# A change to a kernel

A Trainium2 kernel in raw Bass. Each change is traced through the code before it is run; then its result is given, and at the end why.

## The inputs

From the reference program:

~~~python
kernel_name = 'mk_adaln_ffn_d1_seqx_r4_6548fc'
_drawn_inputs = setup_inputs
def setup_inputs(seed: int=0):
    np.random.seed(seed)
    _w = jnp.asarray
    def _rec_inputs():
        import jax
        import jax.numpy as jnp
        _rk = jax.random.key(seed)
        x = -0.000125 + 0.9999 * jax.random.normal(jax.random.fold_in(_rk, 1), (2, 1024, 256), jnp.float32)
        _lenS = 1024 - jax.random.randint(jax.random.fold_in(_rk, 7), (2,), 0, max(1, 1024 // 4) + 1, jnp.int32)
        _lenS2 = 1024 - jax.random.randint(jax.random.fold_in(_rk, 8), (2,), 0, max(1, 1024 // 4) + 1, jnp.int32)
        cond_512 = 0.00782532 + 1.00527 * jax.random.normal(jax.random.fold_in(_rk, 11), (2, 128), jnp.float32)
        return (x, cond_512)
    x, cond_512 = _rec_inputs()
    def _L0_cond_setup():
        import jax, jax.numpy as jnp
        import numpy as np
        IN_DIM = 256
        OUT_DIM = 256
        MU_DIM = 128
        K = 30
        key = jax.random.key(seed)
        k1, k2, k3, k4, k5 = jax.random.split(key, 5)
        B, S = (16, 512)
        x = jax.random.normal(k1, (B, S, IN_DIM), dtype=jnp.float32)
        mu = jax.random.normal(k2, (B, MU_DIM), dtype=jnp.float32)
        W_dec = jax.random.normal(k3, (MU_DIM, (IN_DIM + 1) * K), dtype=jnp.float32) / np.sqrt(MU_DIM)
        b_dec = jax.random.normal(k4, ((IN_DIM + 1) * K,), dtype=jnp.float32) * 0.01
        V = jax.random.normal(k5, (K, OUT_DIM), dtype=jnp.float32) / np.sqrt(K)
        return {'x': x, 'mu': mu, 'W_dec': W_dec, 'b_dec': b_dec, 'V': V}
    _L0_cond_all = _L0_cond_setup()
    _L0_cond_in = {k: v for k, v in _L0_cond_all.items() if k in ('W_dec', 'b_dec', 'V')}
    del _L0_cond_all
    def _L0_ffn_setup():
        import jax, jax.numpy as jnp
        import numpy as np
        E = 8
        K = 2
        D = 256
        H = 256
        B, T = (2, 256)
        key = jax.random.key(seed)
        ks = jax.random.split(key, 6)
        s = 0.02
        return {'x': jax.random.normal(ks[0], (B, T, D), dtype=jnp.float32), 'gate_w': jax.random.normal(ks[1], (E, D), dtype=jnp.float32) * s, 'lb_bias': jnp.zeros((E,), dtype=jnp.float32), 'w1': jax.random.normal(ks[2], (E, H, D), dtype=jnp.float32) * s, 'w2': jax.random.normal(ks[3], (E, D, H), dtype=jnp.float32) * s, 'cfc': jax.random.normal(ks[4], (H, D), dtype=jnp.float32) * s, 'cproj': jax.random.normal(ks[5], (D, H), dtype=jnp.float32) * s}
    _L0_ffn_all = _L0_ffn_setup()
    _L0_ffn_in = {k: v for k, v in _L0_ffn_all.items() if k in ('gate_w', 'lb_bias', 'w1', 'w2', 'cfc', 'cproj')}
    del _L0_ffn_all
    return {'x': x, 'cond_512': cond_512, 'L0_cond_W_dec': _L0_cond_in['W_dec'], 'L0_cond_b_dec': _L0_cond_in['b_dec'], 'L0_cond_V': _L0_cond_in['V'], 'L0_ffn_gate_w': _L0_ffn_in['gate_w'], 'L0_ffn_lb_bias': _L0_ffn_in['lb_bias'], 'L0_ffn_w1': _L0_ffn_in['w1'], 'L0_ffn_w2': _L0_ffn_in['w2'], 'L0_ffn_cfc': _L0_ffn_in['cfc'], 'L0_ffn_cproj': _L0_ffn_in['cproj']}
def setup_inputs(seed=0):
    import zlib
    import numpy as np
    out = dict(_drawn_inputs(seed))
    spreads = {'L0_ffn_lb_bias': (0.0, 0.294)}
    factors = {'L0_cond_b_dec': 2.934}
    for name, (base, spread) in spreads.items():
        noise = np.random.default_rng([zlib.crc32(name.encode()), seed]).standard_normal(out[name].shape)
        drawn = base * np.exp(spread * noise) if base else spread * noise
        out[name] = jnp.asarray(drawn.astype(out[name].dtype))
    for name, factor in factors.items():
        out[name] = (out[name] * factor).astype(out[name].dtype)
    return out
~~~

## The kernel

This version passes the check below. Parts that the changes do not touch are left out, as marked.

~~~python
from contextlib import ExitStack
import concourse.bass as bass
from concourse import mybir
F32 = mybir.dt.float32
BF16 = mybir.dt.bfloat16
F16 = mybir.dt.float16
I32 = mybir.dt.int32
ALU = mybir.AluOpType
ACT = mybir.ActivationFunctionType
X_AXIS = mybir.AxisListType.X
P = 128
BATCH, SEQ, D = 2, 1024, 256
N = BATCH * SEQ
E, H = 8, 256
MU, RANK = 128, 30
KD = D // P
CH = 512
NC = N // CH
CT = CH // P
J = N // P
LANE = 32
PIECES = 4
BLOCK_GROUP = (0, 1, 1, 2)
GROUPS = 3
G_J = [[j for j in range(J) if BLOCK_GROUP[j // NC] == g] for g in range(GROUPS)]
G_TILES = [(2 * len(js) * P + E * (P - 1)) // P for js in G_J]
G_T0 = [sum(G_TILES[:g]) for g in range(GROUPS)]
G_BLOCK = [BLOCK_GROUP.index(g) for g in range(GROUPS)]
NT = sum(G_TILES)
NP = -(-NT // 2)
NTA = G_TILES[0]
NX = NT - NTA
QUAD = 4
XQ = []
for _g in range(GROUPS):
    for _i in range(0, G_TILES[_g], QUAD):
        XQ.append((_g, G_T0[_g] + _i, min(QUAD, G_TILES[_g] - _i)))
NQA = -(-NTA // QUAD)
NXQ = len(XQ)
QUAD_OF = [next(q for q, (g, t0, n) in enumerate(XQ) if t0 <= t < t0 + n) for t in range(NT)]
WK = 4
WG = -(-RANK // WK)
MUZ = 2 * LANE - 1
YRING = 4
HRING = 3
SHARED_RING = 5
VWR = 2
VG = E // VWR
WA_LANES = (0, 0, 0, 1)
WB_LANES = (2, 1, 1)
LOAD_AT = {3: 1, 8: 2}
COMBINE_AT = 15
SHARED_ORDER = (2, 3, 4, 5, 0, 1, 6, 7)
BIG = 3.0e38
_WIDTHS = [("mu", BATCH), ("b_dec", KD * LANE + 1), ("merge", BATCH * LANE), ("spread", P), ("VT32", KD * LANE),
           ("gate", KD * E), ("chunk", NC), ("lb", E), ("rank_score", E), ("VT", KD * P), ("ident", P), ("tile_no", NT)]
# ... lines 57 to 60 left out
PACK = _at
MU_END = COL["mu"][1]
EARLY = COL["rank_score"][1]
F16_TRI, F16_ONES, F16_PACK = 0, P, 2 * P
def build_moe(nc, small, small16, wdec, xT, xrows, w1, w2, out):
    sorted_dram = [None] + [nc.dram_tensor(f"t_sorted{g}", (G_TILES[g] * P, PIECES * LANE), BF16, kind="Internal").ap()
                            for g in range(1, GROUPS)]
    y_dram = [nc.dram_tensor(f"expert_rows{g}", (G_TILES[g] * P, D), F32, kind="Internal").ap() for g in range(GROUPS)]
    vw_dram = nc.dram_tensor("vw_pieces", (3, VG, LANE, VWR * H), BF16, kind="Internal").ap()
    with ExitStack() as ctx:
        def sb(name, shape, dt=F32):
            return ctx.enter_context(nc.sbuf_tensor(name, shape, dt))
        def sem(name):
            return ctx.enter_context(nc.semaphore(name))
# ... lines 75 to 80 left out
        w1_sb = sb("w1_sb", [P, E + 1, KD * H])
        w2_shared = sb("w2_shared", [P, KD * D])
        fin = sb("fin", [P, J, 2, D])
        vw = sb("vw_shared", [P, H])
# ... lines 85 to 92 left out
        t_sb = sb("t_sb", [P, CH])
        t16 = sb("t_pieces", [P, J, PIECES, LANE], BF16)
        xs = sb("xs", [P, NX, PIECES * LANE], BF16)
        xt = sb("xt", [P, NT * P], BF16)
# ... lines 97 to 118 left out
        hs = xt_in[:, :, :, :, :].rearrange("p t k c n -> p (t k c n)").rearrange("p (m n) -> p m n", m=KD)
        acc = w1_sb[:, 0:E, :].rearrange("p e h -> p (e h)").rearrange("p (j d) -> p j d", d=D)
# ... lines 121 to 124 left out
        def col(name, rows=P):
            return pack[0:rows, COL[name][0]:COL[name][1]]
# ... lines 127 to 132 left out
        z_ps = ctx.enter_context(nc.psum_tensor("z_ps", [P, QUAD, 512], F32))
        y_ps = ctx.enter_context(nc.psum_tensor("y_ps", [P, 2, 512], F32))
        route_ps = ctx.enter_context(nc.psum_tensor("route_ps", [P, 512], F32))
        sh_ps = ctx.enter_context(nc.psum_tensor("sh_ps", [P, 512], F32))
# ... lines 137 to 141 left out
        shared_vw_ps = y_ps[:, 1, 0:H]
# ... lines 143 to 150 left out
        shared_w1_loaded = sem("shared_w1_loaded")
        shared_w2_loaded = sem("shared_w2_loaded")
# ... lines 153 to 155 left out
        xrows_loaded = sem("xrows_loaded")
# ... lines 157 to 159 left out
        xs_loaded = [sem(f"xs_loaded{q}") for q in range(NXQ)]
# ... lines 161 to 169 left out
        shared_vw_done = sem("shared_vw_done")
        vw_done = sem("vw_done")
        sh1_done = sem("sh1_done")
# ... lines 173 to 179 left out
        t_even = sem("t_even")
# ... lines 181 to 188 left out
        shared_vw_copied = sem("shared_vw_copied")
# ... lines 190 to 194 left out
        sh_relu = sem("sh_relu")
        sh_square = sem("sh_square")
# ... lines 197 to 202 left out
        ub_ready = sem("ub_ready")
        t_odd = sem("t_odd")
        mu_ready = sem("mu_ready")
        biased_ready = sem("biased_ready")
# ... lines 207 to 211 left out
        weights_ready = sem("weights_ready")
        acc_ready = sem("acc_ready")
        half_ready = sem("half_ready")
        sum_ready = sem("sum_ready")
        out_ready = sem("out_ready")
        def shared_ps(i):
            return z_ps[:, i % SHARED_RING - 1, :] if i % SHARED_RING else sh_ps[:, :]
        def tiles_of_pair(n):
            return min(2, NT - 2 * n)
        def group_of(tile):
            return max(g for g in range(GROUPS) if G_T0[g] <= tile)
        def writes_of(n):
            tiles = range(2 * n, 2 * n + tiles_of_pair(n))
            parts = []
            for g in range(GROUPS):
                mine = [t for t in tiles if group_of(t) == g]
                if mine:
                    parts.append((g, mine[0] - G_T0[g], mine[0] - 2 * n, len(mine)))
            return parts
        def writes_before(n, r):
            return sum(len(writes_of(m)) for m in range(r, n, YRING))
        def hs_cols(j):
            t, c = divmod(j, NC)
            return slice(c * CH + t * P, c * CH + t * P + P)
        block = ctx.enter_context(nc.Block())
        @block.sync
        def _(sp):
            sp.dma_start(pack[:, 0:MU_END], small[:, 0:MU_END]).then_inc(mu_loaded, 16)
            for n in range(WG):
                g = WG - 1 - n
                lo, hi = g * WK * (D + 1), min((g + 1) * WK, RANK) * (D + 1)
                sp.dma_start(wreg[:, lo:hi], wdec[:, lo:hi]).then_inc(wdec_loaded[n], 16)
                if n == 3:
                    sp.dma_start(pack[:, MU_END:EARLY], small[:, MU_END:EARLY]).then_inc(small_loaded, 16)
            for t in range(CT):
                sp.dma_start(xt_in[:, t, :, :, :].rearrange("p k c n -> p (k c n)"), xT[t]).then_inc(x_loaded[t], 16)
            sp.dma_start(pack[:, EARLY:PACK], small[:, EARLY:PACK]).then_inc(consts_loaded, 16)
            sp.dma_start(w1_sb[:, E, :], w1[:, E, :]).then_inc(shared_w1_loaded, 16)
            sp.dma_start(pack16[:, :], small16).then_inc(small16_loaded, 16)
            for r in range(VWR):
                sp.dma_start(w1_sb[:, r * VG:(r + 1) * VG, :], w1[:, r * VG:(r + 1) * VG, :]).then_inc(w1_loaded[r], 16)
            def write_pieces(i):
                sp.dma_start(vw_dram[i].rearrange("g k x -> (g k) x"), wp[:, i, :]).then_inc(vw_written[i], 16)
            def load_pieces(i):
                sp.wait_ge(vw_written[i], 16)
                for table, lanes in ((wa, WA_LANES), (wb, WB_LANES)):
                    for at_, piece in enumerate(lanes):
                        if piece == i:
                            sp.dma_start(table[at_ * LANE:(at_ + 1) * LANE, :, :].rearrange("k (g r) h -> k g (r h)", r=VWR),
                                         vw_dram[i].rearrange("g k x -> k g x")).then_inc(w_loaded, 16)
            sp.wait_ge(vw_hi, 1)
            write_pieces(0)
            sp.wait_ge(vw_mid, 1)
            write_pieces(1)
            sp.wait_ge(vw_lo, 1)
            write_pieces(2)
            for i in range(3):
                load_pieces(i)
            sp.dma_start(acc[:, :, :], xrows).then_inc(xrows_loaded, 16)
            sp.dma_start(w2_shared[:, :], w2[:, E, :]).then_inc(shared_w2_loaded, 16)
            def load_sorted(g):
                sp.wait_ge(scattered[g], 16 * 2 * len(G_J[g]))
                for q, (gq, t0, n) in enumerate(XQ):
                    if gq == g:
                        a = t0 - G_T0[g]
                        sp.dma_start(xt[:, t0 * P:(t0 + n) * P], sorted_dram[g][a * P:(a + n) * P, :], transpose=True)\
                            .then_inc(xs_loaded[q], 16)
            def write_y(n):
                sp.wait_ge(y_copied, n + 1)
                for g, first, at_, count in writes_of(n):
                    sp.dma_start(y_dram[g][first * P:(first + count) * P, :].rearrange("(t p) d -> p t d", p=P),
                                 y_sb[:, n % YRING, at_:at_ + count, :]).then_inc(y_written[n % YRING], 16)
            def write_out(j):
                if j in G_J[0]:
                    sp.wait_ge(acc_ready, SHARED_ORDER.index(j // 2) + 1)
                else:
                    sp.wait_ge(out_ready, (G_J[1] + G_J[2]).index(j) + 1)
                t, c = divmod(j, NC)
                row = c * CH + t * P
                sp.dma_start(out[row:row + P, :], fin[:, j, 1, :]).then_inc(out_written, 16)
            for n in range(NP):
                write_y(n)
                if n in LOAD_AT:
                    load_sorted(LOAD_AT[n])
            for j in G_J[1] + G_J[0] + G_J[2]:
                write_out(j)
            sp.wait_ge(out_written, 16 * J)
        @block.gpsimd
        def _(pool):
            nc.gpsimd.iota(iota[:, :], [[1, NTA * P]], base=0, channel_multiplier=0,
                           allow_small_or_imprecise_dtypes=True).then_inc(iota_ready, 1)
            nc.gpsimd.memset(xs[:, :, :].bitcast(F32), 0.0).then_inc(xs_zero, 1)
            pool.wait_ge(x_loaded[CT - 1], 16)
            pool.wait_ge(xs_zero, 1)
            for g in range(1, GROUPS):
                a = G_T0[g] - NTA
                pool.dma_start(sorted_dram[g].rearrange("(p t) k -> p t k", p=P), xs[:, a:a + G_TILES[g], :]).then_inc(cleared, 16)
            pool.wait_ge(decoded, WG)
            pool.dma_start(w2_in, w2[:, 0:E, :]).then_inc(w2_loaded, 16)
            pool.wait_ge(t_rest_ready, 1)
            pool.wait_ge(t_mid_copied, 1)
            nc.gpsimd.tensor_tensor(t16[:, :, 2, :], t_rest.rearrange("p (j k) -> p j k", k=LANE),
                                    t16[:, :, 1, :], ALU.subtract).then_inc(t_lo_ready, 1)
            pool.wait_ge(t_lo_ready, 1)
            pool.wait_ge(t_hi2_copied, 1)
            pool.wait_ge(cleared, 16 * (GROUPS - 1))
            pool.wait_ge(slots_ready, 1)
            for g in range(1, GROUPS):
                for j in G_J[g]:
                    for c in range(2):
                        nc.gpsimd.indirect_dma_start(
                            out=sorted_dram[g],
                            out_offset=bass.IndirectOffsetOnAxis(ap=slot_i[:, c, j:j + 1], axis=0),
                            in_=t16[:, j, :, :].rearrange("p i k -> p (i k)"), in_offset=None,
                        ).then_inc(scattered[g], 16)
            for g in range(GROUPS):
                last_pair = (G_T0[g] + G_TILES[g] - 1) // 2
                for r in range(YRING):
                    pool.wait_ge(y_written[r], 16 * writes_before(last_pair + 1, r))
                for j in G_J[g]:
                    for c in range(2):
                        nc.gpsimd.indirect_dma_start(
                            out=fin[:, j, c, :], out_offset=None, in_=y_dram[g],
                            in_offset=bass.IndirectOffsetOnAxis(ap=slot_i[:, c, j:j + 1], axis=0),
                        ).then_inc(fin_loaded[j], 16)
        @block.tensor
        def _(pe):
            mm = nc.tensor.matmul
            def vg_product():
                pe.wait_ge(small_loaded, 16)
                vt32 = col("VT32").rearrange("p (k l) -> p k l", k=KD)
                for k in range(KD):
                    for c in range(NC):
                        last = mm(vg_ps[c * LANE:(c + 1) * LANE, :], vt32[:, k, :], gate_w[:, k, :],
                                  start=(k == 0), stop=(k == KD - 1))
                last.then_inc(vg_done, 1)
# ... lines 348 to 363 left out
            for k in range(KD):
                mm(u_ps[:, k * BATCH * LANE:(k + 1) * BATCH * LANE], ut_sb[:, k * P:(k + 1) * P], col("merge"),
                          start=True, stop=True)
            mm(ub_ps, col("spread"), ut_sb[:, D:D + 1], start=True, stop=True).then_inc(u_done, 1)
            def t_product(t):
                pe.wait_ge(x_loaded[t], 16)
                for k in range(KD):
                    for c in range(NC):
                        last = mm(z_ps[c * LANE:(c + 1) * LANE, t, 0:P], u_sb[:, k, c * CH // SEQ, :],
                                  xt_in[:, t, k, c, :], start=(k == 0), stop=(k == KD - 1))
                last.then_inc(t_done, 1)
            def logits(t):
                if t % 2:
                    pe.wait_ge(t_odd, t // 2 + 1)
                else:
                    pe.wait_ge(t_even, t // 2 + 1)
                mm(route_ps[:, t * NC * E:(t + 1) * NC * E], t_sb[:, t * P:(t + 1) * P],
                   vg[:, :, :].rearrange("p c e -> p (c e)"), start=True, stop=True).then_inc(logits_done, 1)
            pe.wait_ge(u_ready, 1)
            pe.wait_ge(vg_ready, 1)
# ... lines 384 to 394 left out
            last.then_inc(rows_done, 1)
            def shared_vw():
                pe.wait_ge(ub_ready, 1)
                for k in range(KD):
                    last = mm(shared_vw_ps, vt[:, k, :], w1_sb[:, E, k * H:(k + 1) * H],
                              start=(k == 0), stop=(k == KD - 1))
                last.then_inc(shared_vw_done, 1)
            def expert_vw(r):
                vt32 = col("VT32").rearrange("p (k l) -> p k l", k=KD)
                for k in range(KD):
                    for g in range(VG):
                        last = mm(vw_ps[g * LANE:(g + 1) * LANE, r * H:(r + 1) * H], vt32[:, k, :],
                                  w1_sb[:, r * VG + g, k * H:(k + 1) * H], start=(k == 0), stop=(k == KD - 1))
                last.then_inc(vw_done, 1)
            def shared_first(m):
                if m == 0:
                    pe.wait_ge(t_odd, CT // 2)
                    pe.wait_ge(shared_vw_copied, 1)
                for c in range(NC):
                    if m:
                        pe.wait_ge(sh_relu, c + 1)
                    lane = slice(c * LANE, (c + 1) * LANE)
                    mm(z_ps[:, c, :], vw[lane, m * P:(m + 1) * P], t_sb[lane, :], start=True, stop=True)\
                        .then_inc(sh1_done, 1)
            def shared_second(i):
                n = SHARED_ORDER[i]
                if i == 0:
                    pe.wait_ge(shared_w2_loaded, 16)
                    pe.wait_ge(sh_square, KD * NC)
                    pe.wait_ge(h_squared, NP)
                if i >= SHARED_RING:
                    pe.wait_ge(acc_ready, i - SHARED_RING + 1)
                for t in range(2):
                    j = 2 * n + t
                    for k in range(KD):
                        last = mm(shared_ps(i)[:, t * D:(t + 1) * D], hs[:, k, hs_cols(j)],
                                  w2_shared[:, k * D:(k + 1) * D], start=(k == 0), stop=(k == KD - 1))
                last.then_inc(sh2_done, 1)
            pe.wait_ge(shared_w1_loaded, 16)
            shared_vw()
            shared_first(0)
            pe.wait_ge(w1_loaded[0], 16)
            expert_vw(0)
            pe.wait_ge(small16_loaded, 16)
            pe.wait_ge(t_rest_ready, 1)
            pe.wait_ge(t_hi2_copied, 1)
            pe.wait_ge(mask_ready, 1)
            for b in range(CT):
                js = G_J[BLOCK_GROUP[b]]
                for j in js:
                    last = mm(totals_ps[:, b * E:(b + 1) * E], ones, mask16[:, j, :], start=(j == js[0]), stop=(j == js[-1]))
            last.then_inc(totals_done, 1)
            pe.wait_ge(sigmoid_done, 1)
            cnt = route_ps[:, 0:J * E]
            mm(cnt, tri, mask16[:, :, :].rearrange("p j e -> p (j e)"), start=True, stop=False)
            for g in range(GROUPS):
                end = G_J[g][-1] + 1
                for j in G_J[g][:-1]:
                    later = end - 1 - j
                    last = mm(route_ps[:, (j + 1) * E:end * E].rearrange("p (j e) -> p j e", e=E), ones,
                              mask16[:, j:j + 1, :].to_broadcast([P, later, E]), start=False,
                              stop=(g == GROUPS - 1 and later == 1))
            last.then_inc(counts_done, 1)
            pe.wait_ge(w1_loaded[1], 16)
            expert_vw(1)
            shared_first(1)
            pe.wait_ge(t_lo_ready, 1)
            for i in range(2 * NC):
                pe.wait_ge(hot_ready, i + 1)
                c, j = i % 2, i // 2
                for b in range(NQA):
                    if i == 0:
                        pe.wait_ge(sh_relu, NC + b + 1)
                    w = XQ[b][2] * P
                    last = mm(z_ps[:, b, 0:w], t16[:, j, :, :].rearrange("p i k -> p (i k)"),
                              hot[:, i % 2, b * QUAD * P:b * QUAD * P + w], start=(i == 0), stop=(i == 2 * NC - 1))
                    if i == 2 * NC - 1:
# ... lines 472 to 475 left out
            def load_owners(q):
                n = min(QUAD, NT - q * QUAD)
                at_ = q % 2 * QUAD
                pe.reg_load(owner_regs[at_:at_ + n], owner[0:1, q * QUAD:q * QUAD + n])
            def owner_of(tile):
                return pe.snap(owner_regs[tile % (2 * QUAD)], min_val=0, max_val=E - 1)
            def first_layer(n):
                if n == 0:
                    pe.wait_ge(w_loaded, 16 * (len(WA_LANES) + len(WB_LANES)))
                if n < 2:
                    pe.wait_ge(xt_copied, 2 * n + 2)
                else:
                    for q in sorted({QUAD_OF[2 * n], QUAD_OF[2 * n + tiles_of_pair(n) - 1]}):
                        if q >= NQA:
                            pe.wait_ge(xs_loaded[q], 16)
                    pe.wait_ge(h_squared, n - 1)
                for t in range(tiles_of_pair(n)):
                    tile = 2 * n + t
                    e = owner_of(tile)
                    for m in range(KD):
                        at_ = z_ps[:, n % 2 * 2 + t, m * P:(m + 1) * P]
                        mm(at_, wa[:, bass.ds(e, 1), m * P:(m + 1) * P].rearrange("p a h -> p (a h)"),
                           xt[:, tile * P:(tile + 1) * P], start=True, stop=False)
                        rows = len(WB_LANES) * LANE
                        last = mm(at_, wb[0:rows, bass.ds(e, 1), m * P:(m + 1) * P].rearrange("p a h -> p (a h)"),
                                  xt[0:rows, tile * P:(tile + 1) * P], start=False, stop=True)
                last.then_inc(z_done, 1)
            def second_layer(n):
                pe.wait_ge(h_squared, n + 1)
                if n < 2:
                    pe.wait_ge(vw_lo, 1)
                else:
                    pe.wait_ge(y_copied, n - 1)
                for t in range(tiles_of_pair(n)):
                    e = owner_of(2 * n + t)
                    for k in range(KD):
                        last = mm(y_ps[:, n % 2, t * D:(t + 1) * D], squares[:, n % HRING, t, k * P:(k + 1) * P],
                                  w2_in[:, bass.ds(e, 1), k * D:(k + 1) * D].rearrange("p a d -> p (a d)"),
                                  start=(k == 0), stop=(k == KD - 1))
                last.then_inc(y_done, 1)
            pe.wait_ge(owners_ready, 1)
            load_owners(0)
            first_layer(0)
            first_layer(1)
            pe.wait_ge(w2_loaded, 16)
            for n in range(NP):
                if n % 2 == 0 and (n + 2) * 2 < NT:
                    load_owners((n + 2) // 2)
                if n + 2 < NP:
                    first_layer(n + 2)
                second_layer(n)
            for i in range(J // 2):
                shared_second(i)
        @block.scalar
        def _(act):
            copy = nc.scalar.activation
            def shared_relu(m, c):
                act.wait_ge(sh1_done, m * NC + c + 1)
                copy(hs[:, m, c * CH:(c + 1) * CH], z_ps[:, c, :], ACT.Relu).then_inc(sh_relu, 1)
            def shared_square(m, c):
                act.wait_ge(sh_relu, m * NC + c + 1)
                part = hs[:, m, c * CH:(c + 1) * CH]
                copy(part, part, ACT.Square).then_inc(sh_square, 1)
            act.wait_ge(mu_loaded, 16)
            copy(warm[:, :], col("mu")[:, 0:1], ACT.Sigmoid)
            act.wait_ge(ub_ready, 1)
            for t in range(0, CT, 2):
                act.wait_ge(t_done, t + 1)
                copy(t_sb[:, t * P:(t + 1) * P], z_ps[:, t, 0:P], ACT.Identity, bias=u_bias[:, :]).then_inc(t_even, 1)
            act.wait_ge(rows_done, 1)
            copy(t16[:, :, 0, :], rows_ps.rearrange("p (j k) -> p j k", k=LANE), ACT.Copy).then_inc(t_hi_copied, 1)
            copy(t16[:, :, 3, :], rows_ps.rearrange("p (j k) -> p j k", k=LANE), ACT.Copy).then_inc(t_hi2_copied, 1)
            act.wait_ge(biased_ready, 1)
            copy(gate_s[:, :, :].rearrange("p j e -> p (j e)"), route_ps[:, 0:J * E], ACT.Sigmoid).then_inc(sigmoid_done, 1)
            act.wait_ge(shared_vw_done, 1)
            copy(vw[:, :], shared_vw_ps, ACT.Copy).then_inc(shared_vw_copied, 1)
            shared_relu(0, 0)
            shared_relu(0, 1)
            act.wait_ge(t_rest_ready, 1)
            copy(t16[:, :, 1, :], t_rest.rearrange("p (j k) -> p j k", k=LANE), ACT.Copy).then_inc(t_mid_copied, 1)
            shared_relu(0, 2)
            shared_relu(0, 3)
            act.wait_ge(vw_done, VWR)
            copy(wp[:, 0, :], vw_ps, ACT.Copy).then_inc(vw_hi, 1)
            shared_relu(1, 0)
            shared_relu(1, 1)
            act.wait_ge(vw_rest_ready, 1)
            copy(wp[:, 1, :], vw_rest, ACT.Copy).then_inc(vw_mid, 1)
            shared_relu(1, 2)
            shared_relu(1, 3)
            for c in range(NC):
                shared_square(0, c)
            def copy_xt(q):
                g, t0, n = XQ[q]
                act.wait_ge(dispatched, q + 1)
                copy(xt[:, t0 * P:(t0 + n) * P], z_ps[:, q, 0:n * P], ACT.Copy).then_inc(xt_copied, 1)
            def relu(n):
                count = tiles_of_pair(n)
                act.wait_ge(z_done, n + 1)
                if n < 2:
                    act.wait_ge(t_lo_ready, 1)
                else:
                    act.wait_ge(h_squared, n - 1)
                at_ = n % 2 * 2
                copy(relus[:, n % 2, 0:count, :], z_ps[:, at_:at_ + count, 0:KD * P], ACT.Relu).then_inc(relu_done, 1)
            def copy_y(n):
                count = tiles_of_pair(n)
                act.wait_ge(y_done, n + 1)
                if n >= YRING:
                    act.wait_ge(y_written[n % YRING], 16 * writes_before(n, n % YRING))
                copy(y_sb[:, n % YRING, 0:count, :],
                     y_ps[:, n % 2, 0:count * D].rearrange("p (t d) -> p t d", d=D), ACT.Copy).then_inc(y_copied, 1)
            for q in range(NQA):
                copy_xt(q)
            relu(0)
            relu(1)
            for n in range(NP):
                if n + 2 < NP:
                    relu(n + 2)
                copy_y(n)
                if n < NC:
                    shared_square(1, n)
        @block.vector
        def _(dve):
            tt, ts, stt, red = (nc.vector.tensor_tensor, nc.vector.tensor_scalar,
                                nc.vector.scalar_tensor_tensor, nc.vector.tensor_reduce)
            steps = [0]
            def step(ins):
                ins.then_inc(route_step, 1)
                steps[0] += 1
                dve.wait_ge(route_step, steps[0])
# ... lines 607 to 613 left out
            tt(vg[:, :, :], vg_ps.unsqueeze(1).to_broadcast([P, NC, E]),
               col("chunk").unsqueeze(2).to_broadcast([P, NC, E]), ALU.mult).then_inc(vg_ready, 1)
            dve.wait_ge(decoded, WG)
            nc.vector.tensor_copy(ut_sb[:, :], ut_ps[:, 0:D + 1]).then_inc(ut_ready, 1)
            dve.wait_ge(u_done, 1)
            tt(u_sb[:, :, :, :], u_ps.rearrange("p (k b l) -> p k b l", k=KD, b=BATCH),
               bdec[:, 0:KD * LANE].rearrange("p (k l) -> p k l", k=KD).unsqueeze(2).to_broadcast([P, KD, BATCH, LANE]),
               ALU.add).then_inc(u_ready, 1)
            tt(u_bias[:, :], ub_ps, bdec[:, KD * LANE:KD * LANE + 1], ALU.add).then_inc(ub_ready, 1)
            dve.wait_ge(ub_ready, 1)
            for t in range(1, CT, 2):
                dve.wait_ge(t_done, t + 1)
                ts(t_sb[:, t * P:(t + 1) * P], z_ps[:, t, 0:P], u_bias[:, :], None, ALU.add).then_inc(t_odd, 1)
            def choose_one(c):
                step(red(best[:, c, :], biased[:, c, :, :], X_AXIS, ALU.max))
                step(tt(score[:, :, :], biased[:, c, :, :],
                        best[:, c, :].unsqueeze(2).to_broadcast([P, J, E]), ALU.is_equal))
                step(tt(score[:, :, :], score[:, :, :],
                        col("rank_score").unsqueeze(1).to_broadcast([P, J, E]), ALU.mult))
                step(red(top_score[:, :], score[:, :, :], X_AXIS, ALU.max))
                step(tt(sel[:, c, :, :], score[:, :, :],
                        top_score[:, :].unsqueeze(2).to_broadcast([P, J, E]), ALU.is_equal))
            dve.wait_ge(logits_done, CT)
            tt(biased[:, 0, :, :], route_ps[:, 0:J * E].rearrange("p (j e) -> p j e", e=E),
               col("lb").unsqueeze(1).to_broadcast([P, J, E]), ALU.add).then_inc(biased_ready, 1)
            dve.wait_ge(biased_ready, 1)
            choose_one(0)
            step(stt(biased[:, 1, :, :], sel[:, 0, :, :], -BIG, biased[:, 0, :, :], ALU.mult, ALU.add))
            choose_one(1)
            tt(mask16[:, :, :], sel[:, 0, :, :], sel[:, 1, :, :], ALU.add).then_inc(mask_ready, 1)
            dve.wait_ge(t_hi_copied, 1)
            dve.wait_ge(t_hi2_copied, 1)
# ... lines 646 to 661 left out
            with nc.allow_low_precision(reason="a slot number is a small whole number"):
                red(slot_i[:, :, :], picked[:, :, :, :], X_AXIS, ALU.add).then_inc(slots_ready, 1)
            step(red(slot_f[:, :, :], picked[:, :, 0:NC, :], X_AXIS, ALU.add))
            def one_hot(i):
                c, j = i % 2, i // 2
                if i >= 2:
                    dve.wait_ge(hot_used, i - 1)
                ts(hot[:, i % 2, 0:NTA * P], iota[:, :], slot_f[:, c, j:j + 1], None, ALU.is_equal).then_inc(hot_ready, 1)
            dve.wait_ge(iota_ready, 1)
            one_hot(0)
            dve.wait_ge(vw_hi, 1)
            tt(vw_rest, vw_ps, wp[:, 0, :], ALU.subtract).then_inc(vw_rest_ready, 1)
            one_hot(1)
            dve.wait_ge(vw_mid, 1)
            dve.wait_ge(vw_rest_ready, 1)
            tt(wp[:, 2, :], vw_rest, wp[:, 1, :], ALU.subtract).then_inc(vw_lo, 1)
            for i in range(2, 5):
                one_hot(i)
# ... lines 680 to 691 left out
            def weigh():
                dve.wait_ge(sigmoid_done, 1)
                step(tt(gate_of[:, :, :, :].rearrange("p c j e -> p c (j e)"),
                        sel[:, :, :, :].rearrange("p c j e -> p c (j e)"),
                        gate_s[:, :, :].rearrange("p j e -> p (j e)").unsqueeze(1).to_broadcast([P, 2, J * E]), ALU.mult))
                step(red(wgt[:, :, :], gate_of[:, :, :, :], X_AXIS, ALU.add))
                step(tt(wsum[:, :], wgt[:, 0, :], wgt[:, 1, :], ALU.add))
                step(ts(wsum[:, :], wsum[:, :], 1e-6, None, ALU.add))
                step(nc.vector.reciprocal(wsum[:, :], wsum[:, :]))
                tt(wgt[:, :, :], wgt[:, :, :], wsum[:, :].unsqueeze(1).to_broadcast([P, 2, J]), ALU.mult)\
                    .then_inc(weights_ready, 1)
            def add_shared(i):
                n = SHARED_ORDER[i]
                dve.wait_ge(sh2_done, i + 1)
                both = shared_ps(i).rearrange("p (t d) -> p t d", d=D)
                if 2 * n in G_J[0]:
                    dve.wait_ge(sum_ready, 2 * n + 2)
                    tt(fin[:, 2 * n:2 * n + 2, 1, :], both, fin[:, 2 * n:2 * n + 2, 1, :], ALU.add).then_inc(acc_ready, 1)
                else:
                    tt(acc[:, 2 * n:2 * n + 2, :], both, acc[:, 2 * n:2 * n + 2, :], ALU.add).then_inc(acc_ready, 1)
            def square(n):
                count = tiles_of_pair(n)
                dve.wait_ge(relu_done, n + 1)
                if n == 0:
                    dve.wait_ge(vw_lo, 1)
                if n >= HRING:
                    dve.wait_ge(y_done, n - HRING + 1)
                at_ = n % 2 * 2
                stt(squares[:, n % HRING, 0:count, :], z_ps[:, at_:at_ + count, 0:KD * P], 0.0,
                    relus[:, n % 2, 0:count, :], ALU.max, ALU.mult).then_inc(h_squared, 1)
            halves = [0]
            def combine(j, done):
                dve.wait_ge(fin_loaded[j], 32)
                halves[0] += 1
                stt(fin[:, j, 0, :], fin[:, j, 0, :], wgt[:, 0, j:j + 1], acc[:, j, :], ALU.mult, ALU.add)\
                    .then_inc(half_ready, 1)
                dve.wait_ge(half_ready, halves[0])
                stt(fin[:, j, 1, :], fin[:, j, 1, :], wgt[:, 1, j:j + 1], fin[:, j, 0, :], ALU.mult, ALU.add)\
                    .then_inc(done, 1)
            for n in range(NP):
                square(n)
                if n == 4:
                    weigh()
                if n == COMBINE_AT:
                    dve.wait_ge(xrows_loaded, 16)
                    dve.wait_ge(weights_ready, 1)
                if 0 <= n - COMBINE_AT < len(G_J[0]):
                    combine(G_J[0][n - COMBINE_AT], sum_ready)
            for i, n in enumerate(SHARED_ORDER):
                add_shared(i)
                if 2 * n in G_J[1]:
                    dve.wait_ge(acc_ready, i + 1)
                    combine(2 * n, out_ready)
                    combine(2 * n + 1, out_ready)
            dve.wait_ge(acc_ready, J // 2)
            for j in G_J[2]:
                combine(j, out_ready)
def kernel(x, cond_512, L0_cond_W_dec, L0_cond_b_dec, L0_cond_V, L0_ffn_gate_w, L0_ffn_lb_bias,
           L0_ffn_w1, L0_ffn_w2, L0_ffn_cfc, L0_ffn_cproj):
    import numpy as np
    import concourse.bacc as bacc
    from concourse.bass_utils import run_bass_kernel_spmd
    def arr(a):
        return np.asarray(a)
    rows = arr(x).reshape(N, D)
    x_t = np.ascontiguousarray(rows.T.reshape(KD, P, NC, CT, P).transpose(3, 1, 0, 2, 4)).reshape(CT, P, KD * NC * P)
    wdec = np.ascontiguousarray(arr(L0_cond_W_dec).reshape(MU, D + 1, RANK).transpose(0, 2, 1)).reshape(MU, -1)
    b_dec = arr(L0_cond_b_dec).reshape(D + 1, RANK)
    small = np.zeros((P, PACK), np.float32)
    def put(name, a):
        small[0:a.shape[0], COL[name][0]:COL[name][1]] = a
# ... lines 763 to 786 left out
    put("lb", np.tile(arr(L0_ffn_lb_bias), (P, 1)))
    put("rank_score", np.tile(np.arange(E, 0, -1, dtype=np.float32), (P, 1)))
    put("tile_no", np.tile(np.concatenate([np.arange(n, dtype=np.float32) * P for n in G_TILES]), (P, 1)))
# ... lines 790 to 793 left out
    def halves(w):
        return w.T.reshape(KD, P, -1).transpose(1, 0, 2).reshape(P, -1)
# ... lines 796 to 798 left out
    w1 = np.ascontiguousarray(np.stack([halves(first[e]) for e in stored], axis=1))
    w2 = np.ascontiguousarray(np.stack([halves(a) for a in second], axis=1))
# ... lines 801 to 804 left out
    args = [nc.dram_tensor(k, a.shape, mybir.dt.from_np(a.dtype), kind="ExternalInput").ap()
            for k, a in arrays.items()]
    out = nc.dram_tensor("out_dram", (N, D), F32, kind="ExternalOutput").ap()
# ... lines 808 to 811 left out
~~~

## The check

Each version is built for the chip and then run in the instruction-level simulator with its race detector on. The run must end, and the outputs must be finite and agree with the reference within bounds. A version can fail by a data race, a semaphore race, a deadlock, NaN or inf, wrong values, a read of memory that it has not written, or a refusal by the build. The simulator fills memory that was never written with NaN and refuses most reads of bytes that still belong to an earlier tile.

## Change 1, to the kernel above

~~~diff
--- before.py
+++ after.py
@@ -43,14 +43,14 @@
 MUZ = 2 * LANE - 1
 YRING = 4
 HRING = 3
-SHARED_RING = 5
 VWR = 2
 VG = E // VWR
 WA_LANES = (0, 0, 0, 1)
 WB_LANES = (2, 1, 1)
-LOAD_AT = {3: 1, 8: 2}
-COMBINE_AT = 15
-SHARED_ORDER = (2, 3, 4, 5, 0, 1, 6, 7)
+LOAD_AT = {3: (4, 5), 4: (6,), 5: (7,), 6: (8,), 7: (9,), 10: (10,), 11: (11,), 12: (12,), 13: (13,)}
+COMBINE_AT = 16
+SHARED_EARLY = 2
+SHARED_ORDER = (0, 1, 2, 3, 4, 5, 6, 7)
 BIG = 3.0e38
 _WIDTHS = [("mu", BATCH), ("b_dec", KD * LANE + 1), ("merge", BATCH * LANE), ("spread", P), ("VT32", KD * LANE),
            ("gate", KD * E), ("chunk", NC), ("lb", E), ("rank_score", E), ("VT", KD * P), ("ident", P), ("tile_no", NT)]
@@ -212,10 +212,13 @@
         weights_ready = sem("weights_ready")
         acc_ready = sem("acc_ready")
         half_ready = sem("half_ready")
-        sum_ready = sem("sum_ready")
         out_ready = sem("out_ready")
+        def sh1_bank(i):
+            return route_ps if i % 2 else sh_ps
         def shared_ps(i):
-            return z_ps[:, i % SHARED_RING - 1, :] if i % SHARED_RING else sh_ps[:, :]
+            if i < SHARED_EARLY:
+                return sh1_bank(i)[:, :]
+            return (z_ps[:, 0, :], z_ps[:, 1, :], z_ps[:, 2, :], z_ps[:, 3, :], route_ps[:, :], sh_ps[:, :])[i - SHARED_EARLY]
         def tiles_of_pair(n):
             return min(2, NT - 2 * n)
         def group_of(tile):
@@ -246,10 +249,10 @@
             for t in range(CT):
                 sp.dma_start(xt_in[:, t, :, :, :].rearrange("p k c n -> p (k c n)"), xT[t]).then_inc(x_loaded[t], 16)
             sp.dma_start(pack[:, EARLY:PACK], small[:, EARLY:PACK]).then_inc(consts_loaded, 16)
-            sp.dma_start(w1_sb[:, E, :], w1[:, E, :]).then_inc(shared_w1_loaded, 16)
             sp.dma_start(pack16[:, :], small16).then_inc(small16_loaded, 16)
             for r in range(VWR):
                 sp.dma_start(w1_sb[:, r * VG:(r + 1) * VG, :], w1[:, r * VG:(r + 1) * VG, :]).then_inc(w1_loaded[r], 16)
+            sp.dma_start(w1_sb[:, E, :], w1[:, E, :]).then_inc(shared_w1_loaded, 16)
             def write_pieces(i):
                 sp.dma_start(vw_dram[i].rearrange("g k x -> (g k) x"), wp[:, i, :]).then_inc(vw_written[i], 16)
             def load_pieces(i):
@@ -263,37 +266,36 @@
             write_pieces(0)
             sp.wait_ge(vw_mid, 1)
             write_pieces(1)
+            load_pieces(0)
             sp.wait_ge(vw_lo, 1)
             write_pieces(2)
-            for i in range(3):
-                load_pieces(i)
+            load_pieces(1)
+            load_pieces(2)
+            sp.dma_start(w2_shared[:, :], w2[:, E, :]).then_inc(shared_w2_loaded, 16)
             sp.dma_start(acc[:, :, :], xrows).then_inc(xrows_loaded, 16)
-            sp.dma_start(w2_shared[:, :], w2[:, E, :]).then_inc(shared_w2_loaded, 16)
-            def load_sorted(g):
+            def load_sorted(q):
+                g, t0, n = XQ[q]
+                a = t0 - G_T0[g]
                 sp.wait_ge(scattered[g], 16 * 2 * len(G_J[g]))
-                for q, (gq, t0, n) in enumerate(XQ):
-                    if gq == g:
-                        a = t0 - G_T0[g]
-                        sp.dma_start(xt[:, t0 * P:(t0 + n) * P], sorted_dram[g][a * P:(a + n) * P, :], transpose=True)\
-                            .then_inc(xs_loaded[q], 16)
+                sp.dma_start(xt[:, t0 * P:(t0 + n) * P], sorted_dram[g][a * P:(a + n) * P, :], transpose=True)\
+                    .then_inc(xs_loaded[q], 16)
             def write_y(n):
                 sp.wait_ge(y_copied, n + 1)
                 for g, first, at_, count in writes_of(n):
                     sp.dma_start(y_dram[g][first * P:(first + count) * P, :].rearrange("(t p) d -> p t d", p=P),
                                  y_sb[:, n % YRING, at_:at_ + count, :]).then_inc(y_written[n % YRING], 16)
             def write_out(j):
-                if j in G_J[0]:
-                    sp.wait_ge(acc_ready, SHARED_ORDER.index(j // 2) + 1)
-                else:
-                    sp.wait_ge(out_ready, (G_J[1] + G_J[2]).index(j) + 1)
+                sp.wait_ge(out_ready, j + 1)
                 t, c = divmod(j, NC)
                 row = c * CH + t * P
                 sp.dma_start(out[row:row + P, :], fin[:, j, 1, :]).then_inc(out_written, 16)
             for n in range(NP):
                 write_y(n)
-                if n in LOAD_AT:
-                    load_sorted(LOAD_AT[n])
-            for j in G_J[1] + G_J[0] + G_J[2]:
+                for q in LOAD_AT.get(n, ()):
+                    load_sorted(q)
+                if 0 <= n - COMBINE_AT - 1 < len(G_J[0]):
+                    write_out(n - COMBINE_AT - 1)
+            for j in range(len(G_J[0]), J):
                 write_out(j)
             sp.wait_ge(out_written, 16 * J)
         @block.gpsimd
@@ -406,33 +408,28 @@
                         last = mm(vw_ps[g * LANE:(g + 1) * LANE, r * H:(r + 1) * H], vt32[:, k, :],
                                   w1_sb[:, r * VG + g, k * H:(k + 1) * H], start=(k == 0), stop=(k == KD - 1))
                 last.then_inc(vw_done, 1)
-            def shared_first(m):
-                if m == 0:
-                    pe.wait_ge(t_odd, CT // 2)
-                    pe.wait_ge(shared_vw_copied, 1)
-                for c in range(NC):
-                    if m:
-                        pe.wait_ge(sh_relu, c + 1)
-                    lane = slice(c * LANE, (c + 1) * LANE)
-                    mm(z_ps[:, c, :], vw[lane, m * P:(m + 1) * P], t_sb[lane, :], start=True, stop=True)\
-                        .then_inc(sh1_done, 1)
+            def shared_first(m, c):
+                i = m * NC + c
+                if i >= 2:
+                    pe.wait_ge(sh_square, i - 1)
+                lane = slice(c * LANE, (c + 1) * LANE)
+                mm(sh1_bank(i)[:, :], vw[lane, m * P:(m + 1) * P], t_sb[lane, :], start=True, stop=True).then_inc(sh1_done, 1)
             def shared_second(i):
                 n = SHARED_ORDER[i]
                 if i == 0:
                     pe.wait_ge(shared_w2_loaded, 16)
+                if i < SHARED_EARLY:
                     pe.wait_ge(sh_square, KD * NC)
+                elif i == SHARED_EARLY:
                     pe.wait_ge(h_squared, NP)
-                if i >= SHARED_RING:
-                    pe.wait_ge(acc_ready, i - SHARED_RING + 1)
+                    pe.wait_ge(acc_ready, SHARED_EARLY)
                 for t in range(2):
                     j = 2 * n + t
                     for k in range(KD):
                         last = mm(shared_ps(i)[:, t * D:(t + 1) * D], hs[:, k, hs_cols(j)],
                                   w2_shared[:, k * D:(k + 1) * D], start=(k == 0), stop=(k == KD - 1))
                 last.then_inc(sh2_done, 1)
-            pe.wait_ge(shared_w1_loaded, 16)
-            shared_vw()
-            shared_first(0)
+            pe.wait_ge(ub_ready, 1)
             pe.wait_ge(w1_loaded[0], 16)
             expert_vw(0)
             pe.wait_ge(small16_loaded, 16)
@@ -457,14 +454,13 @@
             last.then_inc(counts_done, 1)
             pe.wait_ge(w1_loaded[1], 16)
             expert_vw(1)
-            shared_first(1)
             pe.wait_ge(t_lo_ready, 1)
+            pe.wait_ge(t_even, CT // 2)
+            pe.wait_ge(t_odd, CT // 2)
             for i in range(2 * NC):
                 pe.wait_ge(hot_ready, i + 1)
                 c, j = i % 2, i // 2
                 for b in range(NQA):
-                    if i == 0:
-                        pe.wait_ge(sh_relu, NC + b + 1)
                     w = XQ[b][2] * P
                     last = mm(z_ps[:, b, 0:w], t16[:, j, :, :].rearrange("p i k -> p (i k)"),
                               hot[:, i % 2, b * QUAD * P:b * QUAD * P + w], start=(i == 0), stop=(i == 2 * NC - 1))
@@ -515,27 +511,34 @@
                 last.then_inc(y_done, 1)
             pe.wait_ge(owners_ready, 1)
             load_owners(0)
+            pe.wait_ge(shared_w1_loaded, 16)
+            shared_vw()
             first_layer(0)
             first_layer(1)
+            pe.wait_ge(shared_vw_copied, 1)
+            shared_first(0, 0)
+            shared_first(0, 1)
             pe.wait_ge(w2_loaded, 16)
             for n in range(NP):
                 if n % 2 == 0 and (n + 2) * 2 < NT:
                     load_owners((n + 2) // 2)
                 if n + 2 < NP:
+                    if n + 2 == G_T0[1] // 2:
+                        for i in range(SHARED_EARLY):
+                            shared_second(i)
                     first_layer(n + 2)
                 second_layer(n)
-            for i in range(J // 2):
+                if n < 3:
+                    shared_first((n + 1) // 2, (n + 1) % 2 * 2)
+                    shared_first((n + 1) // 2, (n + 1) % 2 * 2 + 1)
+            for i in range(SHARED_EARLY, J // 2):
                 shared_second(i)
         @block.scalar
         def _(act):
             copy = nc.scalar.activation
             def shared_relu(m, c):
                 act.wait_ge(sh1_done, m * NC + c + 1)
-                copy(hs[:, m, c * CH:(c + 1) * CH], z_ps[:, c, :], ACT.Relu).then_inc(sh_relu, 1)
-            def shared_square(m, c):
-                act.wait_ge(sh_relu, m * NC + c + 1)
-                part = hs[:, m, c * CH:(c + 1) * CH]
-                copy(part, part, ACT.Square).then_inc(sh_square, 1)
+                copy(hs[:, m, c * CH:(c + 1) * CH], sh1_bank(m * NC + c)[:, :], ACT.Relu).then_inc(sh_relu, 1)
             act.wait_ge(mu_loaded, 16)
             copy(warm[:, :], col("mu")[:, 0:1], ACT.Sigmoid)
             act.wait_ge(ub_ready, 1)
@@ -547,24 +550,12 @@
             copy(t16[:, :, 3, :], rows_ps.rearrange("p (j k) -> p j k", k=LANE), ACT.Copy).then_inc(t_hi2_copied, 1)
             act.wait_ge(biased_ready, 1)
             copy(gate_s[:, :, :].rearrange("p j e -> p (j e)"), route_ps[:, 0:J * E], ACT.Sigmoid).then_inc(sigmoid_done, 1)
-            act.wait_ge(shared_vw_done, 1)
-            copy(vw[:, :], shared_vw_ps, ACT.Copy).then_inc(shared_vw_copied, 1)
-            shared_relu(0, 0)
-            shared_relu(0, 1)
             act.wait_ge(t_rest_ready, 1)
             copy(t16[:, :, 1, :], t_rest.rearrange("p (j k) -> p j k", k=LANE), ACT.Copy).then_inc(t_mid_copied, 1)
-            shared_relu(0, 2)
-            shared_relu(0, 3)
             act.wait_ge(vw_done, VWR)
             copy(wp[:, 0, :], vw_ps, ACT.Copy).then_inc(vw_hi, 1)
-            shared_relu(1, 0)
-            shared_relu(1, 1)
             act.wait_ge(vw_rest_ready, 1)
             copy(wp[:, 1, :], vw_rest, ACT.Copy).then_inc(vw_mid, 1)
-            shared_relu(1, 2)
-            shared_relu(1, 3)
-            for c in range(NC):
-                shared_square(0, c)
             def copy_xt(q):
                 g, t0, n = XQ[q]
                 act.wait_ge(dispatched, q + 1)
@@ -587,14 +578,19 @@
                      y_ps[:, n % 2, 0:count * D].rearrange("p (t d) -> p t d", d=D), ACT.Copy).then_inc(y_copied, 1)
             for q in range(NQA):
                 copy_xt(q)
+            act.wait_ge(shared_vw_done, 1)
+            copy(vw[:, :], shared_vw_ps, ACT.Copy).then_inc(shared_vw_copied, 1)
             relu(0)
             relu(1)
+            shared_relu(0, 0)
+            shared_relu(0, 1)
             for n in range(NP):
                 if n + 2 < NP:
                     relu(n + 2)
                 copy_y(n)
-                if n < NC:
-                    shared_square(1, n)
+                if n < 3:
+                    shared_relu((n + 1) // 2, (n + 1) % 2 * 2)
+                    shared_relu((n + 1) // 2, (n + 1) % 2 * 2 + 1)
         @block.vector
         def _(dve):
             tt, ts, stt, red = (nc.vector.tensor_tensor, nc.vector.tensor_scalar,
@@ -704,11 +700,7 @@
                 n = SHARED_ORDER[i]
                 dve.wait_ge(sh2_done, i + 1)
                 both = shared_ps(i).rearrange("p (t d) -> p t d", d=D)
-                if 2 * n in G_J[0]:
-                    dve.wait_ge(sum_ready, 2 * n + 2)
-                    tt(fin[:, 2 * n:2 * n + 2, 1, :], both, fin[:, 2 * n:2 * n + 2, 1, :], ALU.add).then_inc(acc_ready, 1)
-                else:
-                    tt(acc[:, 2 * n:2 * n + 2, :], both, acc[:, 2 * n:2 * n + 2, :], ALU.add).then_inc(acc_ready, 1)
+                tt(acc[:, 2 * n:2 * n + 2, :], both, acc[:, 2 * n:2 * n + 2, :], ALU.add).then_inc(acc_ready, 1)
             def square(n):
                 count = tiles_of_pair(n)
                 dve.wait_ge(relu_done, n + 1)
@@ -719,33 +711,50 @@
                 at_ = n % 2 * 2
                 stt(squares[:, n % HRING, 0:count, :], z_ps[:, at_:at_ + count, 0:KD * P], 0.0,
                     relus[:, n % 2, 0:count, :], ALU.max, ALU.mult).then_inc(h_squared, 1)
+            def shared_square(m, c):
+                dve.wait_ge(sh_relu, m * NC + c + 1)
+                part = hs[:, m, c * CH:(c + 1) * CH]
+                stt(part, sh1_bank(m * NC + c)[:, :], 0.0, part, ALU.max, ALU.mult).then_inc(sh_square, 1)
             halves = [0]
-            def combine(j, done):
+            def combine(j):
                 dve.wait_ge(fin_loaded[j], 32)
                 halves[0] += 1
                 stt(fin[:, j, 0, :], fin[:, j, 0, :], wgt[:, 0, j:j + 1], acc[:, j, :], ALU.mult, ALU.add)\
                     .then_inc(half_ready, 1)
                 dve.wait_ge(half_ready, halves[0])
                 stt(fin[:, j, 1, :], fin[:, j, 1, :], wgt[:, 1, j:j + 1], fin[:, j, 0, :], ALU.mult, ALU.add)\
-                    .then_inc(done, 1)
+                    .then_inc(out_ready, 1)
+            square(0)
+            square(1)
+            shared_square(0, 0)
+            shared_square(0, 1)
             for n in range(NP):
-                square(n)
-                if n == 4:
+                if n + 2 < NP:
+                    square(n + 2)
+                if n < 3:
+                    shared_square((n + 1) // 2, (n + 1) % 2 * 2)
+                    shared_square((n + 1) // 2, (n + 1) % 2 * 2 + 1)
+                if n == 3:
                     weigh()
+                if n + 3 == G_T0[1] // 2:
+                    dve.wait_ge(xrows_loaded, 16)
+                    for i in range(SHARED_EARLY):
+                        add_shared(i)
                 if n == COMBINE_AT:
-                    dve.wait_ge(xrows_loaded, 16)
+                    dve.wait_ge(acc_ready, SHARED_EARLY)
                     dve.wait_ge(weights_ready, 1)
                 if 0 <= n - COMBINE_AT < len(G_J[0]):
-                    combine(G_J[0][n - COMBINE_AT], sum_ready)
-            for i, n in enumerate(SHARED_ORDER):
+                    combine(G_J[0][n - COMBINE_AT])
+            for i in range(SHARED_EARLY, J // 2):
+                n = SHARED_ORDER[i]
                 add_shared(i)
                 if 2 * n in G_J[1]:
                     dve.wait_ge(acc_ready, i + 1)
-                    combine(2 * n, out_ready)
-                    combine(2 * n + 1, out_ready)
+                    combine(2 * n)
+                    combine(2 * n + 1)
             dve.wait_ge(acc_ready, J // 2)
             for j in G_J[2]:
-                combine(j, out_ready)
+                combine(j)
 def kernel(x, cond_512, L0_cond_W_dec, L0_cond_b_dec, L0_cond_V, L0_ffn_gate_w, L0_ffn_lb_bias,
            L0_ffn_w1, L0_ffn_w2, L0_ffn_cfc, L0_ffn_cproj):
     import numpy as np
~~~

### Trace

1. Diff hunks in order.
 - Constants: `SHARED_RING` goes, `SHARED_EARLY = 2`, `LOAD_AT` maps pairs to quads, `COMBINE_AT = 16`, `SHARED_ORDER` becomes the identity.
 - Banks: `sh1_bank` alternates `sh_ps`/`route_ps`; `shared_ps` is remapped; `sum_ready` goes.
 - SP: `w1_sb[:, E]` loads after the experts; `load_pieces(0)` precedes `write_pieces(2)`; `w2_shared` precedes `acc`; `load_sorted` works per quad; `write_out` waits on `out_ready`, partly inside the pair loop.
 - PE: `shared_vw` and `shared_first` move after `owners_ready`; `shared_second(0..1)` moves into the pair loop; dispatch waits change.
 - ACT: shared relus and the `vw` copy move; squares leave.
 - DVE: `shared_square` arrives; `square` runs two ahead; `add_shared`, `weigh` and `combine` are rescheduled.

2. Constants. `G_J` = 0..3, 4..11, 12..15. `G_TILES` = 2040//128 = 15, 3064//128 = 23, 15. `NT` = 53, `NP` = 27, `G_T0` = 0, 15, 38. Quads 0..3 are group 0, 4..9 group 1 (tiles 15,19,23,27,31,35), 10..13 group 2 (38,42,46,50). `LOAD_AT` names each of 4..13 exactly once.

3. Do sorted loads arrive without a cycle? Quad 4 is first needed by pair 7 (tiles 14, 15), issued by PE at n=5; SP loads it after `write_y(3)`, which needs only `second_layer(3)`. Quad 9 (tile 35, pair 17) is needed at n=15 and loaded after pair 7. Quad 10 (tile 38, pair 19, n=17) is loaded after pair 10. Quad 13 (tile 50, pair 25, n=23) is loaded after pair 13. Each load waits `scattered[g]`, whose Pool producers need nothing later from SP. All transposes are on SP, one stream. No cycle.

4. SP preparation. `load_pieces(0)` waits `vw_written[0]`; PE still waits for all seven `w_loaded` increments. The `acc` load overwrites `w1_sb[:, 0:E]`. Are the expert weights still being read? SP has waited `vw_lo`, which follows `vw_rest_ready`, `vw_hi` and `vw_done` of 2, so `expert_vw(1)` is finished. Slot `E` lies outside `acc` (8*512 = 16*256 columns), so the late `shared_vw` reads intact data behind `shared_w1_loaded`. Whether `wa`/`wb` alias an early buffer is in left-out lines.

5. PE before dispatch. The old `shared_vw` supplied `ub_ready`; it is now waited directly before `expert_vw(0)`. The old `shared_first(0)` supplied `t_odd` and, through ACT order, `t_even`. Dispatch overwrites `z_ps` banks 0..3, which held the t products: `pe.wait_ge(t_even, CT // 2)` and `pe.wait_ge(t_odd, CT // 2)` cover both readers. The removed `sh_relu` waits guarded z reads that no longer exist. The bank of `rows_ps` is left out; `t_hi2_copied` and `t_rest_ready` are waited before totals, as before.

6. `shared_vw` writes `y_ps[:, 1, 0:H]` after `owners_ready`. Could `vw_ps` sit in that bank and still be read? ACT's read finished at `vw_hi`, which DVE waited; DVE's own subtract precedes the later one-hots and owners on its queue, and the Trainium skill gives VectorE as strict FIFO. ACT then copies `vw` after the four `copy_xt`, and `shared_vw_copied` is waited on PE before `shared_first` and so before `second_layer(1)` rewrites bank 1. Closed. No loop: ACT needs `shared_vw_done`, whose PE producer precedes `first_layer(0)`.

7. `sh_ps` and `route_ps` under `shared_first`. Earlier readers are the sigmoid (`sigmoid_done` waited on PE), rows (`t_lo_ready`) and DVE routing reads that precede `owners_ready`. Pairs: before the loop (0,0),(0,1); n=0 gives (0,2),(0,3); n=1 (1,0),(1,1); n=2 (1,2),(1,3). Indices 0..7, the same on PE, ACT and DVE. For i=2 PE waits `sh_square` 1, which is i=0 squared, the last reader of `sh_ps`; for i=7 it waits 6, which is i=5 on `route_ps`. ACT and DVE do not collide in a bank, because DVE waits `sh_relu` i+1.

8. Is `shared_square` legal and right? `stt(part, sh1_bank(...), 0.0, part, max, mult)` has one PSUM input and one SBUF input, with output exactly over the SBUF input. It gives max(z,0)·relu(z) = relu². ACT wrote `part` before `sh_relu`. `hs` overlays `xt_in` and is written later than before, so the t products are long done.

9. Early pipeline cycle check. DVE: squares 0, 1, shared 0, 1, then square(2). `relu(2)` comes after shared relus 0, 1 on ACT, and those need `sh1_done` 2, issued by PE before n=0. `first_layer(2)` needs `h_squared` 1. Then `shared_first(0,2)` needs `sh_square` 1. Square(3) needs `y_done` 1, already issued at n=0. Middle trip n=10: square(12) needs `y_done` 10, from `second_layer(9)`; `first_layer(12)` needs `h_squared` 11. Last: n=24 squares 26; n=25, 26 square nothing. Progress holds.

10. Early second layer. PE at n=5, before `first_layer(7)`, waits `shared_w2_loaded` and `sh_square` 8 (all `hs` ready, both banks free), and writes `sh_ps` and `route_ps`. DVE at n=4, after square(6), waits `xrows_loaded` and `sh2_done` 1, 2. Does PE reach n=5 while DVE stands there? `second_layer(4)` needs `h_squared` 5 and `y_copied` 3, both available. `xrows` was issued before SP's pair loop. No cycle.

11. Tail banks. i=2..5 use z banks 0..3 after `h_squared` 27, which also implies every relu. i=6 and 7 reuse `route_ps` and `sh_ps` after `acc_ready` 2, the reads by `add_shared(1)` and `(0)`. Each of i=2..7 has a distinct bank, so dropping the ring wait is covered.

12. Combine and output. DVE n=16..19 combines j=0..3 after `acc_ready` 2 and `weights_ready` (`weigh` now at n=3). Blocks 0 and 1 of the identity order are exactly j=0..3. Then i=2..5 combine 4..11, each behind `acc_ready` i+1, and 12..15 follow `acc_ready` 8; so `out_ready` reaches j+1 exactly at j. SP at n=17..20 writes 0..3. Can `write_out(0)` block DVE's n=16? Its combine needs `fin_loaded[0]`, hence y writes of pairs 0..7, long issued. `copy_y(22)` needs `write_y(18)`, while DVE's combines 0..3 need only squares up to 21. No cycle. Each j is written once; 16 writes in all.

13. Leftovers. `sum_ready` has no printed remaining user, no tensor grows, and every semaphore keeps one incrementing queue per threshold. Aliases in the left-out allocation lines cannot be checked, above all under the earlier `load_pieces(0)`.

14. Weighing. No printed fault was found. The riskiest new access is `shared_first` and the early `shared_second` reusing `sh_ps`/`route_ps` amid the expert loop, closed by `pe.wait_ge(sh_square, i - 1)`, `pe.wait_ge(sh_square, KD * NC)` and `pe.wait_ge(acc_ready, SHARED_EARLY)`. The forecast is that the version passes, with the remaining doubt on hidden aliases.

Verdict before the run: it passes the check (chance of passing: 87 in 100).

### Result

The version passed the check. It also gave the right result on a Trainium2 chip.

## Why change 1 passed

A near version deadlocked:

~~~text
DeadlockException: Deadlock detected!
simulate(): machine quiescent with 22 timeline(s) still parked — deadlock:
  Core 0: ACT waits for PE, PE waits for ACT.
  Core 0: ACT is stuck at I-2918 (EventSemaphore, just before kernel.py:575): z_done (Sem179) is 7 and must be >= 8. PE I-1201 (Matmult, kernel.py:496) would add 1, but comes 20 instructions after I-1152, where PE is stuck; 19 more instructions would add to it.
  Core 0: PE is stuck at I-1152 (Matmult, kernel.py:429): sh_square (Sem197) is 6 and must be >= 8. ACT I-2924 (Activation, kernel.py:545) would add 1, but comes 4 instructions after I-2918, where ACT is stuck; 1 more instruction would add to it.
[cut]
~~~

From that version to this one (the hunks that bear on the fault; 2 others are left out):

~~~diff
--- before.py
+++ after.py
@@ -540,8 +540,4 @@
                 act.wait_ge(sh1_done, m * NC + c + 1)
                 copy(hs[:, m, c * CH:(c + 1) * CH], sh1_bank(m * NC + c)[:, :], ACT.Relu).then_inc(sh_relu, 1)
-            def shared_square(m, c):
-                act.wait_ge(sh_relu, m * NC + c + 1)
-                part = hs[:, m, c * CH:(c + 1) * CH]
-                copy(part, part, ACT.Square).then_inc(sh_square, 1)
             act.wait_ge(mu_loaded, 16)
             copy(warm[:, :], col("mu")[:, 0:1], ACT.Sigmoid)
@@ -596,7 +592,4 @@
                     shared_relu((n + 1) // 2, (n + 1) % 2 * 2)
                     shared_relu((n + 1) // 2, (n + 1) % 2 * 2 + 1)
-                if 2 <= n < 2 + NC:
-                    shared_square(0, n - 2)
-                    shared_square(1, n - 2)
         @block.vector
         def _(dve):
@@ -719,4 +712,8 @@
                 stt(squares[:, n % HRING, 0:count, :], z_ps[:, at_:at_ + count, 0:KD * P], 0.0,
                     relus[:, n % 2, 0:count, :], ALU.max, ALU.mult).then_inc(h_squared, 1)
+            def shared_square(m, c):
+                dve.wait_ge(sh_relu, m * NC + c + 1)
+                part = hs[:, m, c * CH:(c + 1) * CH]
+                stt(part, sh1_bank(m * NC + c)[:, :], 0.0, part, ALU.max, ALU.mult).then_inc(sh_square, 1)
             halves = [0]
             def combine(j):
@@ -728,9 +725,17 @@
                 stt(fin[:, j, 1, :], fin[:, j, 1, :], wgt[:, 1, j:j + 1], fin[:, j, 0, :], ALU.mult, ALU.add)\
                     .then_inc(out_ready, 1)
+            square(0)
+            square(1)
+            shared_square(0, 0)
+            shared_square(0, 1)
             for n in range(NP):
-                square(n)
-                if n == 4:
+                if n + 2 < NP:
+                    square(n + 2)
+                if n < 3:
+                    shared_square((n + 1) // 2, (n + 1) % 2 * 2)
+                    shared_square((n + 1) // 2, (n + 1) % 2 * 2 + 1)
+                if n == 3:
                     weigh()
-                if n + 1 == G_T0[1] // 2:
+                if n + 3 == G_T0[1] // 2:
                     dve.wait_ge(xrows_loaded, 16)
                     for i in range(SHARED_EARLY):
~~~

The easiest place to break was `shared_second(i)` inside the pair loop. With `n + 2 == G_T0[1] // 2` (n = 5), PE waits for `sh_square` 8 before it issues `first_layer(7)`, so nothing behind `first_layer(7)` may produce those eight squares.

In the near version ACT did the squares at `if 2 <= n < 2 + NC:`, after `relu(n + 2)`. ACT's n = 2, 3, 4 gave six. At n = 5, `relu(7)` needs `z_done` 8, which only `first_layer(7)` gives. PE sat before that call, at a matmul that waits for `sh_square` 8; the message puts the matmul that would raise `z_done` 20 instructions later on the same queue. This is the message: `z_done` 7 of 8, `sh_square` 6 of 8, each engine waiting for the other.

Here DVE does the squares: two before its loop and two at each n < 3, the last behind `square(4)`. That needs `first_layer(4)`, which PE issues at its n = 2, and the last shared relus, on ACT at n = 2. All eight therefore complete without pair 7.

Because DVE now also reads the PSUM bank, `pe.wait_ge(sh_square, i - 1)` replaces the `sh_relu` wait and keeps PE from overwriting a bank before that read. The deciding rule, that a wait must not precede on its own queue the instruction its producer depends on, comes from the code and the message.

The trace in hindsight. The forecast was right. Steps 7, 9 and 10 decided it: indices 0..7 finish by n = 2, pairs 0 to 4 progress, and PE's wait for `sh_square` 8 at n = 5 is met. Step 10 asserts that wait as met and leaves the production count to step 7. It never says that `relu(7)` needs `first_layer(7)`, the edge the near version hit.



Recounted: tiles 15, 23, 15; 27 pairs; seven piece loads; quads 4 to 13 once each.

Steps 4, 5, 6, 7 and 13 rest partly on left-out lines: buffer aliases, the banks of `rows_ps` and `vw_ps`, the DVE reads before `owners_ready`. The pass settles those doubts for the simulator, and the reported correct chip result adds evidence for the chip.

To carry over. When work shared by engines is hoisted into a software-pipelined loop, list every increment its wait needs and check that the producing queue reaches them without needing the stage that the waiting queue issues just after the wait.
